# A change to a kernel

A Trainium2 kernel in raw Bass. Each change is traced through the code before it is run; then its result is given, and at the end why.

## The inputs

The reference program's inputs, by name, type and shape:

~~~text
L0_attn_x: float32 [16, 256, 128]
L0_attn_Wq: float32 [128, 128]
L0_attn_Wk: float32 [128, 128]
L0_attn_Wv: float32 [128, 128]
L0_attn_Wo: float32 [128, 128]
L0_ffn_Wr: float32 [8, 128]
L0_ffn_A: float32 [8, 64, 128]
L0_ffn_Bw: float32 [8, 128, 64]
L1_attn_Wq: float32 [128, 128]
L1_attn_Wk: float32 [128, 128]
L1_attn_Wv: float32 [128, 256]
L1_attn_Wg: float32 [128, 256]
L1_attn_Wo: float32 [256, 128]
L1_attn_gn_weight: float32 [64]
L1_ffn_Wqkv: float32 [6, 128, 3072]
L1_ffn_q_scale: float32 [6, 64]
L1_ffn_k_scale: float32 [6, 64]
L1_ffn_Wo: float32 [6, 1024, 128]
L1_ffn_ln_g: float32 [6, 128]
L1_ffn_ln_b: float32 [6, 128]
L1_ffn_W1: float32 [6, 128, 682]
L1_ffn_b1: float32 [6, 682]
L1_ffn_W2: float32 [6, 341, 128]
L1_ffn_b2: float32 [6, 128]
~~~

## The kernel

This version passes the check below. Parts that the changes do not touch are left out, as marked.

~~~python
from contextlib import ExitStack
import numpy as np
import concourse.bass as bass
from concourse import mybir
F32 = mybir.dt.float32
BF16 = mybir.dt.bfloat16
ALU = mybir.AluOpType
ACT = mybir.ActivationFunctionType
AX = mybir.AxisListType.X
P = 128
B, T, D = 16, 256, 128
PAD = 40
# ... lines 13 to 18 left out
PER = CH // T
# ... lines 20 to 26 left out
HALF = 8
# ... lines 28 to 46 left out
def passed(count):
    return count + 1
# ... lines 49 to 53 left out
def program(nc, h, out):
# ... lines 55 to 57 left out
    def sem(name):
        if name not in sems:
            sems[name] = nc.alloc_semaphore(name)
        return sems[name]
    xT = sb("xT", [P, B + 1, PAD + T])
# ... lines 63 to 65 left out
    norm = sb("norm", [P, B * T])
    logv = sb("logv", [P, B * T])
    eps_col = sb("eps_col", [P, 1])
    banks = nc.alloc_psum_tensor("banks", [P, 8, 512], F32)
# ... lines 70 to 97 left out
    with nc.Block() as block:
        @block.sync
        def _(sp):
# ... lines 101 to 103 left out
            for b in range(0, B, 4):
                load(xT[:, b:b + 4, PAD:], h["x"][:, b:b + 4, :])
# ... lines 106 to 114 left out
            for name in COUNTED:
                sp.sem_inc(sem(name), 1)
            sp.sem_inc(sem("m_residual"), NCH)
            sp.wait_ge(loaded, 16 * n_loads[0])
        @block.vector
        def _(dve):
            nc.vector.memset(xT[:, :, 0:PAD], 0.0)
            nc.vector.memset(xT[:, B, PAD:], 0.0)
            nc.vector.memset(mean_w[:], 1.0 / D)
            nc.vector.memset(eps_col[:], EPS)
    layer_norm(nc, sem, 0, xT, norm, logv, mean_w, eps_col, banks)
    head_attention(nc, sem, xT, norm, banks, ident, a_w, a_hm, a_mask)
    layer_norm(nc, sem, 1, xT, norm, logv, mean_w, eps_col, banks)
    experts(nc, sem, xT, norm, banks, ident, e_wr, e_a, e_b, e_spread, e_before)
    layer_norm(nc, sem, 2, xT, norm, logv, mean_w, eps_col, banks)
    retention(nc, sem, xT, norm, logv, banks, ident, eps_col, r_w, r_wv, r_wg, r_wo, r_gn, r_tab, r_decay, r_hm)
    layer_norm(nc, sem, 3, xT, norm, logv, mean_w, eps_col, banks)
    kept = sb("kept", [P, B, T])
    moved = sem("moved")
    with nc.Block() as block:
        @block.vector
        def _(dve):
            nc.vector.tensor_tensor(centre_w[:], ident[:], mean_w[:], ALU.subtract)
            for b in range(0, B, PER):
                nc.vector.tensor_copy(kept[:, b:b + PER, :], xT[:, b:b + PER, PAD:PAD + T]).then_inc(moved, 1)
        @block.scalar
        def _(act):
            for b in range(0, B, PER):
                act.wait_ge(moved, b // PER + 1)
                nc.scalar.activation(xT[:, b:b + PER, PAD:PAD + T],
                                     norm[:, b * T:(b + PER) * T].rearrange("p (b t) -> p b t", b=PER), ACT.Copy)
    layers(nc, sem, h, xT, norm, logv, banks, ident, mean_w, centre_w, eps_col, w_qk, w_v, w_o, w_base, w_scl, w_tab,
           w_mask, m_w1, m_w2, m_col)
    stored, summed = sem("stored"), sem("summed")
    with nc.Block() as block:
        @block.vector
        def _(dve):
            for b in range(0, B, PER):
                nc.vector.tensor_tensor(kept[:, b:b + PER, :], kept[:, b:b + PER, :], xT[:, b:b + PER, PAD:PAD + T],
                                        ALU.add).then_inc(summed, 1)
# ... lines 155 to 160 left out
def layer_norm(nc, sem, turn, xT, norm, logv, mean_w, eps_col, banks):
    mean_in, centred = sem("ln_mean"), sem("ln_centred")
    squared, var_in, logged = sem("ln_squared"), sem("ln_var"), sem("ln_logged")
    inverse, scaled = sem("ln_inverse"), sem("ln_scaled")
# ... lines 165 to 169 left out
    def stream(c):
        return xT[:, c * PER:(c + 1) * PER, PAD:PAD + T]
    with nc.Block() as block:
# ... lines 173 to 184 left out
        def _(dve):
            for c in range(NCH):
                dve.wait_ge(mean_in, passed(done + c + 1))
                nc.vector.tensor_tensor(of(chunk(norm, c)), stream(c), of(banks[:, c, :]), ALU.subtract)\
                    .then_inc(centred, 1)
            dve.wait_ge(centred, passed(done + NCH))
            for c in range(NCH):
                dve.wait_ge(inverse, passed(done + c + 1))
                nc.vector.tensor_tensor(chunk(norm, c), chunk(norm, c), chunk(logv, c), ALU.mult).then_inc(scaled, 1)
        @block.gpsimd
        def _(pool):
            for c in range(NCH):
                pool.wait_ge(centred, passed(done + c + 1))
                nc.gpsimd.tensor_tensor(chunk(logv, c), chunk(norm, c), chunk(norm, c), ALU.mult).then_inc(squared, 1)
        @block.scalar
        def _(act):
            for c in range(NCH):
                act.wait_ge(var_in, passed(done + c + 1))
                nc.scalar.activation(chunk(logv, c), banks[:, c, :], ACT.Ln, bias=eps_col[:]).then_inc(logged, 1)
            act.wait_ge(logged, passed(done + NCH))
            for c in range(NCH):
                nc.scalar.activation(chunk(logv, c), chunk(logv, c), ACT.Exp, scale=-0.5).then_inc(inverse, 1)
@scoped
def head_attention(nc, sem, sb, xT, norm, banks, ident, w, head_mask, mask):
    ROUNDS, LAG = 4, 3
    WIDE = 40
    xa = [sb(f"a_x{i}", [P, T]) for i in range(2)]
    kT = [sb(f"a_kT{i}", [P, T]) for i in range(2)]
    qm = [sb(f"a_qm{i}", [P, ROUNDS, T]) for i in range(2)]
    v = [sb(f"a_v{i}", [P, TILES, 4, ROUNDS * WIDE]) for i in range(2)]
    ones = sb("a_ones", [P, ROUNDS * WIDE])
    zeros = sb("a_zeros", [P, 256])
    sc = [sb(f"a_sc{i}", [P, 4, 3 * P]) for i in range(2)]
    pr = [sb(f"a_pr{i}", [P, 4, 3 * P]) for i in range(2)]
    prT = [sb(f"a_prT{i}", [P, 4, 3, P]) for i in range(2)]
    mx = [sb(f"a_mx{i}", [P, 2, 4]) for i in range(2)]
    rtotal = sb("a_rtotal", [P, T])
    oT = sb("a_oT", [P, T])
    S = {n: sem("a_" + n) for n in (
        "cleared xcopy proj qmasked vproj vtaken scored masked copied maxed centred0 centred1 exped turned "
        "taken valued logged inverse odone wo_done added").split()}
    def pipeline(eng, iteration):
        def one(j, k, b, live, more):
# ... lines 228 to 243 stand in the diff
        @block.gpsimd
        def _(pool):
            for i in range(2):
                nc.gpsimd.memset(v[i][:], 0.0).then_inc(S["cleared"], 1)
            def copy(b, k):
# ... lines 249 to 262 stand in the diff
                    nc.gpsimd.tensor_tensor(sc[c][:, :, 0:P], sc[c][:, :, 0:P],
                                            mx[c][:, 0].unsqueeze(2).broadcast_to([P, 4, P]), ALU.subtract)\
                        .then_inc(S["centred0"], 1)
            pipeline(pool, iteration)
        @block.tensor
        def _(pe):
            def project(b, k):
                pe.wait_ge(S["xcopy"], passed(b + 1))
                nc.tensor.matmul(banks[:, 6, 0:T], w[:, 0, :], xa[k][:], start=True, stop=True)
                nc.tensor.matmul(banks[:, 6, T:2 * T], w[:, 1, :], xa[k][:], start=True, stop=True)\
                    .then_inc(S["proj"], 1)
            def project_values(b, k):
                pe.wait_ge(S["qmasked"], passed(b + 1))
                pe.sem_inc(sem("gate"), 1)
                for t in range(TILES):
                    last = nc.tensor.matmul(banks[:, 6, t * P:(t + 1) * P], xa[k][:, t * P:(t + 1) * P], w[:, 2, :],
                                            start=True, stop=True)
                last.then_inc(S["vproj"], 1)
            def iteration(j, k, b, n, live, more):
                j2, j3 = (j - 2) % ROUNDS, (j - 3) % ROUNDS
                k3 = k if j == 3 else 1 - k
                def turn(part):
                    for s in range(4):
                        last = nc.tensor.transpose(banks[:, 4 + part % 2, s * P:(s + 1) * P],
# ... lines 287 to 292 stand in the diff
                    if live(1):
                        pe.wait_ge(S["copied"], passed(n(1)))
                    pe.sem_inc(sem("gate"), 1)
                    for t in range(TILES):
                        for s in range(4):
                            rows = slice(32 * s, 32 * s + 32)
                            last = nc.tensor.matmul(banks[:, s, t * P:t * P + (t + 1) * P],
# ... lines 300 to 305 stand in the diff
                    if live(3):
                        pe.wait_ge(S["taken"], passed(n(3) * 3))
                        pe.sem_inc(sem("gate"), 1)
                    turn(0)
                    turn(1)
                if live(3):
                    pe.wait_ge(S["taken"], passed(n(3) * 3))
                    if j3 == 0:
                        pe.wait_ge(S["vtaken"], passed((b if j == 3 else b - 1) + 1))
                        if live(7):
                            pe.wait_ge(S["odone"], passed(b if j == 3 else b - 1))
                        pe.sem_inc(sem("gate"), 1)
                        nc.tensor.matmul(banks[:, 7, :], zeros[:, 0:64].bitcast(BF16), zeros[:].bitcast(BF16),
                                         start=True, stop=False)
                    pe.sem_inc(sem("gate"), 1)
                    for t in range(TILES):
                        for add_up in range(2):
                            for s in range(4):
                                cols = slice(32 * j3, 32 * j3 + 32)
                                stationary = ones[:, cols] if add_up else v[k3][:, t, s, cols]
                                lo = T * add_up + P * t
                                last = nc.tensor.matmul(
                                    banks[32 * s:32 * s + 32, 7, lo:lo + (2 - t) * P], stationary,
# ... lines 329 to 340 stand in the diff
                    pe.sem_inc(sem("gate"), 1)
                    nc.tensor.matmul(banks[:, 6, 0:T], w[:, 3, :], oT[:], start=True, stop=True)\
                        .then_inc(S["wo_done"], 1)
                if live(2):
                    pe.wait_ge(S["taken"], passed(n(2) * 3 - 2))
                    pe.sem_inc(sem("gate"), 1)
                    turn(2)
            pe.wait_ge(S["cleared"], passed(5))
            project(0, 0)
            project_values(0, 0)
            pipeline(pe, iteration)
        @block.vector
        def _(dve):
            blocks = ones[:].rearrange("p (j x) -> p j x", x=WIDE)
# ... lines 355 to 366 stand in the diff
                    if live(3):
                        dve.wait_ge(S["centred0"], passed(n(3)))
# ... lines 369 to 378 stand in the diff
                    if live(2):
                        dve.wait_ge(S["exped"], passed(n(2)))
                    nc.vector.tensor_tensor(
                        sc[c][:].rearrange("p s (a k) -> p s a k", k=P)[:, :, 0::2],
# ... lines 383 to 391 stand in the diff
            nc.scalar.preload_act_table_set("natural_log_exp_and_others")
            def take_queries_keys(b, k):
                act.wait_ge(S["proj"], passed(b + 1))
                nc.scalar.activation(kT[k][:], banks[:, 6, T:2 * T], ACT.Copy)
                for r in range(ROUNDS):
                    last = nc.scalar.activation(qm[k][:, r, :], banks[:, 6, 0:T], ACT.Copy,
                                                scale=head_mask[:, r:r + 1])
                last.then_inc(S["qmasked"], 1)
            def take_values(b, k):
                act.wait_ge(S["vproj"], passed(b + 1))
                nc.scalar.activation(
                    v[k][:].rearrange("p t s (j x) -> p (t s) j x", x=WIDE)[:, :, :, 0:AD],
                    banks[:, 6, 0:TILES * P].rearrange("p (s j d) -> p s j d", j=ROUNDS, d=AD), ACT.Copy)\
                    .then_inc(S["vtaken"], 1)
            def invert(b):
                act.wait_ge(S["valued"], passed(b * ROUNDS))
                nc.scalar.activation(rtotal[:], banks[:, 7, T:2 * T], ACT.Ln).then_inc(S["logged"], 1)
                act.wait_ge(S["logged"], passed(b))
                nc.scalar.activation(rtotal[:], rtotal[:], ACT.Exp, scale=-1.0).then_inc(S["inverse"], 1)
            def iteration(j, k, b, n, live, more):
                j1, j2 = (j - 1) % ROUNDS, (j - 2) % ROUNDS
                def take(part):
                    act.wait_ge(S["turned"], passed(n(2) * 3 - 2 + part))
                    nc.scalar.activation(prT[j2 % 2][:].rearrange("p s a q -> p (s a q)")[:, part * 512:(part + 1) * 512],
                                         banks[:, 4 + part % 2, :], ACT.Copy).then_inc(S["taken"], 1)
                if live(2):
                    if live(4):
# ... lines 419 to 443 stand in the diff
            pipeline(act, iteration)
@scoped
def experts(nc, sem, sb, xT, norm, banks, ident, wr, ea, eb, spread, before):
    lg = sb("e_lg", [B, E])
    top = sb("e_top", [B, 1])
    ahead = sb("e_ahead", [B, E, E])
    ties = sb("e_ties", [B, E, E])
    rank = sb("e_rank", [B, E])
    ex = sb("e_ex", [B, E])
    tot = sb("e_tot", [B, 1])
    gates = sb("e_gates", [B, E])
    gT = sb("e_gT", [E, B])
    gcol = sb("e_gcol", [P, EC, B])
    bg = [sb(f"e_bg{i}", [P, EC, P]) for i in range(2)]
    wb = [sb(f"e_wb{i}", [P, P]) for i in range(2)]
    chain, on_pe, on_act = sem("e_chain"), sem("e_pe"), sem("e_act")
    gated, mixed, made, applied, added = (sem("e_gated"), sem("e_mixed"), sem("e_made"), sem("e_applied"),
                                          sem("e_added"))
    steps = [0]
    with nc.Block() as block:
        @block.tensor
        def _(pe):
            first = norm[:].rearrange("p (b t) -> p b t", b=B)[:, :, 0]
            nc.tensor.matmul(banks[0:B, 4, 0:E], first, wr[:], start=True, stop=True).then_inc(on_pe, 1)
            pe.wait_ge(on_act, 2)
            nc.tensor.transpose(banks[0:E, 5, 0:B], gates[:], ident[0:B, 0:B]).then_inc(on_pe, 1)
            pe.wait_ge(on_act, 3)
            for c in range(EC):
                last = nc.tensor.matmul(banks[:, 6, c * B:(c + 1) * B], spread[:, c * P:(c + 1) * P], gT[:],
                                        start=True, stop=True)
            last.then_inc(on_pe, 1)
            with pe.Fori(0, B // 2) as i:
                for k in range(2):
                    b = i * 2 + k
                    pe.wait_ge(gated, passed(b + 1))
                    pe.wait_ge(made, passed(i * 2))
                    for c in range(EC):
                        last = nc.tensor.matmul(banks[:, k, 0:P], ea[:, c, :], bg[k][:, c, :],
                                                start=(c == 0), stop=(c == EC - 1))
                    last.then_inc(mixed, 1)
                for k in range(2):
                    b = i * 2 + k
                    pe.wait_ge(made, passed(b + 1))
                    pe.wait_ge(added, passed(i * 2))
                    nc.tensor.matmul(banks[:, 2 + k, 0:T], wb[k][:], norm[:, bass.ds(b * T, T)],
                                     start=True, stop=True).then_inc(applied, 1)
        @block.vector
        def _(dve):
# ... lines 492 to 498 left out
            other, own = lg[:].unsqueeze(1).broadcast_to([B, E, E]), lg[:].unsqueeze(2).broadcast_to([B, E, E])
            link(nc.vector.tensor_tensor(ahead[:], other, own, ALU.is_gt))
            link(nc.vector.tensor_tensor(ties[:], other, own, ALU.is_equal))
            link(nc.vector.tensor_tensor(ties[:], ties[:], before[:], ALU.mult))
            link(nc.vector.tensor_tensor(ahead[:], ahead[:], ties[:], ALU.add))
            link(nc.vector.tensor_reduce(rank[:], ahead[:], AX, ALU.add))
            link(nc.vector.tensor_scalar(rank[:], rank[:], 2.0, None, ALU.is_lt))
            link(nc.vector.tensor_scalar(ex[:], lg[:], top[:], None, ALU.subtract))
            dve.wait_ge(on_act, 1)
            link(nc.vector.tensor_tensor(ex[:], ex[:], rank[:], ALU.mult))
            link(nc.vector.tensor_reduce(tot[:], ex[:], AX, ALU.add))
            link(nc.vector.reciprocal(tot[:], tot[:]))
            nc.vector.tensor_scalar(gates[:], ex[:], tot[:], None, ALU.mult).then_inc(on_act, 1)
# ... lines 512 to 515 left out
            with dve.Fori(0, B // 2) as i:
                for k in range(2):
                    b = i * 2 + k
                    dve.wait_ge(mixed, passed(i * 2))
                    nc.vector.tensor_tensor(bg[k][:], eb[:], gcol[:, :, bass.ds(b, 1)].broadcast_to([P, EC, P]),
                                            ALU.mult).then_inc(gated, 1)
                for k in range(2):
# ... lines 523 to 525 left out
                    nc.vector.tensor_tensor(wb[k][:], banks[:, k, 0:P], ident[:], ALU.add).then_inc(made, 1)
                for k in range(2):
                    b = i * 2 + k
                    dve.wait_ge(applied, passed(b + 1))
                    rows = xT[:, bass.ds(b, 1), PAD:PAD + T].rearrange("p b t -> p (b t)")
                    nc.vector.tensor_tensor(rows, rows, banks[:, 2 + k, 0:T], ALU.add).then_inc(added, 1)
# ... lines 532 to 536 left out
def retention(nc, sem, sb, xT, norm, spare, banks, ident, eps_col, w, wv, wg, wo, gn, tab, decay, head_mask):
    xa = sb("r_x", [P, T])
# ... lines 539 to 549 left out
    oT = sb("r_oT", [P, 2, T])
    xcopy, qk, vg, qktaken, rotated = sem("r_xcopy"), sem("r_qk"), sem("r_vg"), sem("r_qktaken"), sem("r_rotated")
# ... lines 552 to 554 left out
    gated, turned, took, wo_done, added = sem("r_gated"), sem("r_turned"), sem("r_took"), sem("r_wo"), sem("r_added")
    ready, kmasked = sem("r_ready"), sem("r_kmasked")
    def pipeline(eng, iteration):
        for i in range(2):
            iteration(i, i, lambda lag: lag <= i)
        with eng.Fori(1, B // 2) as half:
            for k in range(2):
                iteration(half * 2 + k, k, lambda lag: True)
        for i in range(B, B + 2):
            iteration(i, i % 2, lambda lag: lag > i - B)
    with nc.Block() as block:
        @block.gpsimd
        def _(pool):
            nc.gpsimd.memset(power[:], -0.5).then_inc(ready, 1)
            pool.wait_ge(ready, passed(1))
            def iteration(i, k, live):
                if live(0):
                    pool.wait_ge(vg, passed(i))
                    pool.sem_inc(sem("gate"), 1)
                    nc.gpsimd.tensor_copy(xa[:], norm[:, bass.ds(i * T, T)]).then_inc(xcopy, 1)
                    pool.wait_ge(rotated, passed(i + 1))
                    pool.wait_ge(scored, passed(i))
                    nc.gpsimd.tensor_tensor(km[:], rot[:, 1, :].unsqueeze(1).broadcast_to([P, RH, T]),
                                            head_mask[:].unsqueeze(2).broadcast_to([P, RH, T]), ALU.mult)\
# ... lines 579 to 584 left out
        def _(pe):
            def iteration(i, k, live):
                if live(0):
                    pe.wait_ge(xcopy, passed(i + 1))
# ... lines 589 to 591 left out
                    for j in range(4):
                        last = nc.tensor.matmul(banks[:, j % 2, (j // 2) * T:(j // 2 + 1) * T], w[:, j, :], xa[:],
# ... lines 594 to 596 left out
                    if live(2):
                        pe.wait_ge(added, passed(i - 2))
                    for t in range(TILES):
                        cols = slice(t * RH * RV, (t + 1) * RH * RV)
                        nc.tensor.matmul(banks[:, 2, cols], xa[:, t * P:(t + 1) * P], wv[:], start=True, stop=True)
                        last = nc.tensor.matmul(banks[:, 3, cols], xa[:, t * P:(t + 1) * P], wg[:],
# ... lines 603 to 640 left out
                if live(2):
# ... lines 642 to 644 left out
                    else:
                        pe.wait_ge(added, passed(i - 2))
                    for c in range(2):
                        last = nc.tensor.matmul(banks[:, 3, 0:T], wo[:, c, :], oT[:, c, :], start=(c == 0), stop=(c == 1))
                    last.then_inc(wo_done, 1)
            pipeline(pe, iteration)
        @block.vector
        def _(dve):
            def iteration(i, k, live):
                if live(0):
# ... lines 655 to 657 left out
                    nc.vector.tensor_tensor(rot[:].rearrange("p a t -> p (a t)"), banks[:, 0, :],
                                            tab[:, 0, :, :].rearrange("p a t -> p (a t)"), ALU.mult).then_inc(qktaken, 1)
                    nc.vector.tensor_tensor(rot2[:].rearrange("p a t -> p (a t)"), banks[:, 1, :],
                                            tab[:, 1, :, :].rearrange("p a t -> p (a t)"), ALU.mult).then_inc(qktaken, 1)
                    dve.wait_ge(qktaken, passed(i * 2 + 2))
                    nc.vector.tensor_tensor(rot[:], rot[:], rot2[:], ALU.add).then_inc(rotated, 1)
                o = osb[1 - k]
                if live(1):
                    dve.wait_ge(squared, passed(i))
                    dve.wait_ge(inv, passed(i - 1))
                    nc.vector.tensor_reduce(ss[:], osq[:], AX, ALU.add).then_inc(sums, 1)
                    dve.wait_ge(sums, passed(i))
                    nc.vector.tensor_scalar(ss[:], ss[:], 1.0 / RV, EPS, ALU.mult, ALU.add).then_inc(ssum, 1)
                    if live(2):
                        dve.wait_ge(turned, passed(i - 2))
                    nc.vector.tensor_tensor(o[:], banks[:, 7, :].rearrange("p (h d) -> p h d", d=RV),
                                            gn[:].unsqueeze(1).broadcast_to([P, TILES * RH, RV]), ALU.mult)\
                        .then_inc(weighted, 1)
                if live(0):
                    dve.wait_ge(scored, passed(i + 1))
                    nc.vector.tensor_tensor(att[:, :, 0:2, :].rearrange("p h a q -> p h (a q)"),
                                            banks[:, 4:6, :].rearrange("p b (h q) -> p (b h) q", q=T),
                                            decay[:], ALU.mult).then_inc(decayed, 1)
                    nc.vector.tensor_tensor(att[:, :, 2, :], banks[:, 6, :].rearrange("p (h q) -> p h q", q=P),
                                            decay[:, :, 0:P], ALU.mult).then_inc(decayed, 1)
                if live(1):
                    dve.wait_ge(inv, passed(i))
                    dve.wait_ge(weighted, passed(i))
                    nc.vector.tensor_tensor(o[:], o[:], rs[:].unsqueeze(2).broadcast_to([P, TILES * RH, RV]),
                                            ALU.mult).then_inc(scaled, 1)
                    dve.wait_ge(scaled, passed(i))
                    nc.vector.tensor_tensor(o[:].rearrange("p h d -> p (h d)"), o[:].rearrange("p h d -> p (h d)"),
                                            g[1 - k][:].rearrange("p t n -> p (t n)"), ALU.mult).then_inc(gated, 1)
                if live(2):
                    dve.wait_ge(wo_done, passed(i - 1))
                    rows = xT[:, bass.ds(i - 2, 1), PAD:PAD + T].rearrange("p b t -> p (b t)")
                    nc.vector.tensor_tensor(rows, rows, banks[:, 3, 0:T], ALU.add).then_inc(added, 1)
            pipeline(dve, iteration)
        @block.scalar
        def _(act):
            def iteration(i, k, live):
                if live(0):
# ... lines 700 to 704 left out
                    nc.scalar.activation(v[k][:].rearrange("p t n -> p (t n)"), banks[:, 2, :], ACT.Copy)\
# ... lines 706 to 711 left out
                if live(2):
                    act.wait_ge(turned, passed(i - 1))
                    nc.scalar.activation(oT[:].rearrange("p c t -> p (c t)"), banks[:, 0, :], ACT.Copy).then_inc(took, 1)
            pipeline(act, iteration)
@scoped
def layers(nc, sem, sb, h, xT, spare0, spare1, banks, ident, mean_w, centre_w, eps_col, wqk, wv, wo, base, scl, tab,
           mask, w1, w2, col):
    N = B * STEPS
    LAG = 4
# ... lines 721 to 733 left out
    mx = [sb(f"w_mx{i}", [P, HALF]) for i in range(2)]
# ... lines 735 to 739 left out
    def slot(buf, i, rows=P):
        return buf[0:rows, i * CH:(i + 1) * CH]
# ... lines 742 to 746 left out
    S = {n: sem("w_" + n) for n in (
        "weights mlp_weights shifted0 shifted1 fused fused_taken0 fused_taken1 qk q_squared k_squared k_rotated q_rotated sums "
        "guarded logged rnorm added normed turned q_turned k_turned u_made u_taken edged scored masked maxed centred "
        "exped totalled total_logged inverse weighted p_turned p_taken valued y_taken y_turned residual ready tabled").split()}
    M = {n: sem("m_" + n) for n in (
        "early shifted centred squared var logged inverse scaled normed up gelued made down residual").split()}
# ... lines 753 to 755 left out
    def tiles(layer, j, seq, lag):
        return layer * TILES * B + seq * TILES + (j - lag + 1) // 2
    def pipeline(eng, layer, iteration):
        def one(j, seq, live):
            iteration(j, seq, lambda lag: layer * N + seq * STEPS + (j - lag + 1), live)
        for j in range(STEPS):
            one(j, 0, lambda lag: lag <= j)
        with eng.Fori(1, B) as seq:
            for j in range(STEPS):
                one(j, seq, lambda lag: True)
        for j in range(LAG):
            one(j, B, lambda lag: lag > j)
# ... lines 768 to 781 left out
    with nc.Block() as block:
        @block.sync
        def _(sp):
            with sp.Fori(0, DEPTH) as layer:
                sp.wait_ge(M["residual"], finished(layer, 0))
                sp.sem_inc(sem("gate"), 1)
                for dst, name in ((w1, "m_w1"), (w2, "m_w2"), (col, "m_col")):
                    sp.dma_start(dst[:], h[name][bass.ds(layer, 1)].squeeze(0)).then_inc(S["mlp_weights"], 16)
                sp.wait_ge(S["u_made"], passed((layer + 1) * N * 2))
                sp.sem_inc(sem("gate"), 1)
                sp.wait_ge(S["tabled"], passed(layer + 1))
                sp.sem_inc(sem("gate"), 1)
                load_window_weights(sp, S["weights"], h, (layer + 1) % DEPTH, wqk, wv, wo, scl)
        @block.gpsimd
        def _(pool):
# ... lines 797 to 800 left out
            pool.sem_inc(sem("gate"), 1)
            def one_layer(layer):
                def shift_chunk(c, k):
                    pool.wait_ge(S["residual"], passed(layer * B * TILES + 2 * TILES * (c + 1)))
                    pool.wait_ge(M["centred"], passed(layer * NCH + c - 1))
                    pool.sem_inc(sem("gate"), 1)
                    made = (layer * (NCH - 2) + c - 2) * 2
                    for rows, back in ((slice(0, 64), 0), (slice(64, P), 1)):
                        nc.gpsimd.tensor_copy(xm[k][rows, :].rearrange("p (b t) -> p b t", b=PER),
                                              xT[rows, bass.ds(c * PER, PER), PAD - back:PAD - back + T])\
                            .then_inc(M["shifted"], 1)
                        pool.wait_ge(M["shifted"], passed(made + 1 + back))
                        pool.sem_inc(sem("gate"), 1)
                def iteration(j, seq, n, live):
                    j2 = (j - 2) % STEPS
                    def add(i, name):
                        pool.wait_ge(S[name], passed(n(0) * 2))
                        v1 = t1[j % 2][:, i * C:(i + 1) * C].rearrange("p (h s d) -> p h s d", s=2, d=WD // 2)
                        v2 = t2[j % 2][:, i * C:(i + 1) * C].rearrange("p (h s d) -> p h s d", s=2, d=WD // 2)
                        nc.gpsimd.tensor_tensor(v1, v1, v2[:, :, ::-1, :], ALU.add).then_inc(S["added"], 1)
                    if live(0):
                        add(1, "k_rotated")
                    if live(2) and j2 < 2:
# ... lines 824 to 826 left out
                        pool.sem_inc(sem("gate"), 1)
                        nc.gpsimd.tensor_copy(edge[j2][:], us[j2][:, NWIN - 1]).then_inc(S["edged"], 1)
                    if live(0):
                        add(0, "q_rotated")
                        pool.wait_ge(S["rnorm"], passed(n(0)))
                        pool.wait_ge(S["added"], passed(n(0) * 2))
                        for i in range(2):
                            v1 = t1[j % 2][:, i * C:(i + 1) * C].rearrange("p (h d) -> p h d", d=WD)
                            nc.gpsimd.tensor_tensor(v1, v1, rn[j % 2][:, i * HALF:(i + 1) * HALF].unsqueeze(2)
                                                    .broadcast_to([P, HALF, WD]), ALU.mult).then_inc(S["normed"], 1)
                    if live(2):
                        pool.wait_ge(S["inverse"], passed(n(2)))
                        p = pr[j % 2]
                        nc.gpsimd.tensor_tensor(p[:], p[:], rl[j % 2][:].unsqueeze(1).unsqueeze(3)
                                                .broadcast_to([P, 2, HALF, WIN]), ALU.mult).then_inc(S["weighted"], 1)
# ... lines 842 to 848 left out
        def _(pe):
            def fuse(turn, part):
                for par in range(2):
                    if part == 1:
                        pe.wait_ge(S["fused_taken0"], passed(turn * 2 + par + 1))
                        pe.sem_inc(sem("gate"), 1)
                    rows = slice(64 * par, 64 * par + 64)
                    for g in range(NPAIR):
                        last = nc.tensor.matmul(fused_bank(par)[:, g], wv[rows, part * NPAIR + g, :],
                                                wo[rows, part * NPAIR + g, :], start=True, stop=True)
                    last.then_inc(S["fused"], 1)
            def one_layer(layer):
                done = layer * NCH
                def centre(c, k, early=False):
# ... lines 863 to 871 left out
                    pe.sem_inc(sem("gate"), 1)
                    nc.tensor.matmul(banks[:, XC, :], centre_w[:], xm[k], start=True, stop=True).then_inc(M["centred"], 1)
                def variance(c):
                    pe.wait_ge(M["squared"], passed(done + c + 1))
                    pe.sem_inc(sem("gate"), 1)
                    nc.tensor.matmul(banks[:, VAR, :], mean_w[:], squares, start=True, stop=True).then_inc(M["var"], 1)
                def up(c, k, m, early=False):
# ... lines 879 to 883 left out
                    pe.sem_inc(sem("gate"), 1)
# ... lines 885 to 888 left out
                def down(c, k):
                    pe.wait_ge(M["residual"], finished(layer, c - 1))
                    for m in range(MG):
                        pe.wait_ge(M["made"], passed((done + c) * MG + m + 1))
                        pe.sem_inc(sem("gate"), 1)
# ... lines 894 to 896 left out
                def iteration(j, seq, n, live):
# ... lines 898 to 901 left out
                    def project(i):
                        nc.tensor.matmul(banks[:, i, :], x[:], wqk[:, i * INNER + hh * C:i * INNER + (hh + 1) * C],
                                         start=True, stop=True).then_inc(S["qk"], 1)
                    def turn(i):
                        pe.wait_ge(S["normed"], passed((n(1) - 1) * 2 + i + 1))
                        pe.sem_inc(sem("gate"), 1)
# ... lines 908 to 912 left out
                    def values(a):
                        if live(1) or a:
                            pe.wait_ge(S["u_taken"], passed((n(0) - 1) * 2 + a))
                        pe.sem_inc(sem("gate"), 1)
# ... lines 917 to 925 left out
                    def turn_probabilities():
# ... lines 927 to 929 left out
                        pe.sem_inc(sem("gate"), 1)
# ... lines 931 to 934 left out
                    def apply_probabilities():
# ... lines 936 to 944 left out
                        pe.sem_inc(sem("gate"), 1)
# ... lines 946 to 962 left out
                    def scores():
# ... lines 964 to 967 left out
                        pe.sem_inc(sem("gate"), 1)
                        tk, hk = j1 // 2, j1 % 2
                        for par in range(2):
                            rows = slice(64 * par, 64 * par + 64)
                            bank = banks[:, 5 + par, 0:2 * P].rearrange("p (a g r) -> p g a r", a=2, r=WIN)
                            for g in range(NPAIR):
                                for w in range(NWIN):
                                    lo = tk * P + WIN * w
                                    last = nc.tensor.matmul(
                                        bank[WIN * w:WIN * (w + 1), g],
                                        qT[j1 % 2][rows, g, WIN * w:WIN * (w + 1)],
                                        kT[rows, hk * NPAIR + g, lo:lo + 2 * WIN].rearrange("p (a r) -> p a r", r=WIN),
                                        start=True, stop=True)
                        last.then_inc(S["scored"], 1)
                    if live(0):
# ... lines 983 to 989 left out
                        pe.sem_inc(sem("gate"), 1)
                        project(1)
# ... lines 992 to 1001 left out
                    if live(0):
                        if live(1):
                            pe.wait_ge(S["q_rotated"], passed((n(0) - 1) * 2))
                        pe.sem_inc(sem("gate"), 1)
                        project(0)
# ... lines 1007 to 1010 left out
                    if live(4) and j % 2 == 1:
                        pe.wait_ge(S["y_taken"], passed(tiles(layer, j, seq, 4)))
                        pe.sem_inc(sem("gate"), 1)
# ... lines 1014 to 1042 left out
                pe.sem_inc(sem("gate"), 1)
# ... lines 1044 to 1047 left out
                pe.sem_inc(sem("gate"), 1)
# ... lines 1049 to 1059 left out
        def _(dve):
            def tables():
                nc.vector.tensor_tensor(tab[:], base[:], scl[:].unsqueeze(1).broadcast_to([P, 2 * TILES, 2 * WD]),
                                        ALU.mult).then_inc(S["tabled"], 1)
# ... lines 1064 to 1067 left out
            def one_layer(layer):
                done = layer * NCH
                def normalise(c, k):
                    dve.wait_ge(M["inverse"], passed(done + c + 1))
                    nc.vector.tensor_tensor(nm[k], banks[:, XC, :], scales, ALU.mult).then_inc(M["scaled"], 1)
                    dve.wait_ge(M["scaled"], passed(done + c + 1))
                    nc.vector.tensor_scalar(nm[k], nm[k], col[:, 0:1], col[:, 1:2], ALU.mult, ALU.add)\
                        .then_inc(M["normed"], 1)
                def hidden(c, k, m):
                    dve.wait_ge(M["gelued"], passed((done + c) * MG + m + 1))
                    nc.vector.scalar_tensor_tensor(out=hid[k][m], in0=banks[0:MC, UP[(k + m) % 2][0], :],
                                                   scalar=b1(m, 0), in1=gel[m], op0=ALU.add, op1=ALU.mult)\
                        .then_inc(M["made"], 1)
                def add_chunk(c, k):
                    dve.wait_ge(M["down"], passed(done + c + 1))
                    rows = xT[:, bass.ds(c * PER, PER), PAD:PAD + T]
                    nc.vector.scalar_tensor_tensor(
                        out=rows, in0=banks[:, DOWN[k], :].rearrange("p (b t) -> p b t", b=PER),
                        scalar=col[:, 2:3], in1=rows, op0=ALU.add, op1=ALU.add).then_inc(M["residual"], 1)
                def iteration(j, seq, n, live):
                    t, j2 = j // 2, (j - 2) % STEPS
                    tail = not live(0)
                    def rotate(i, name):
                        src = banks[:, i, :].rearrange("p (h d) -> p h d", d=WD)
                        for cs, dst in ((0, t1), (1, t2)):
                            nc.vector.tensor_tensor(
                                dst[j % 2][:, i * C:(i + 1) * C].rearrange("p (h d) -> p h d", d=WD), src,
                                tab[:, 2 * t + cs, i * WD:(i + 1) * WD].unsqueeze(1).broadcast_to([P, HALF, WD]),
                                ALU.mult).then_inc(S[name], 1)
                    if live(2):
                        dve.wait_ge(S["scored"], passed(n(2)))
                        score = banks[:, 5:7, 0:2 * P].rearrange("p b (a n) -> p b a n", a=2)
                        nc.vector.tensor_tensor(score, score, mask[:, j2 // 2].unsqueeze(1).broadcast_to([P, 2, 2, P]),
                                                ALU.add).then_inc(S["masked"], 1)
                        dve.wait_ge(S["masked"], passed(n(2)))
                        heads = banks[:, 5:7, 0:2 * P].rearrange("p b (a g r) -> p b g a r", a=2, r=WIN)
                        nc.vector.tensor_reduce(mx[j2 % 2][:], heads, mybir.AxisListType.XY, ALU.max)\
                            .then_inc(S["maxed"], 1)
                        dve.wait_ge(S["maxed"], passed(n(2)))
                        if live(4):
                            dve.wait_ge(S["p_turned"], passed(n(4)))
                        for par in range(2):
                            nc.vector.tensor_tensor(
                                pr[j2 % 2][:, :, par * NPAIR:(par + 1) * NPAIR].rearrange("p a g r -> p g a r"),
                                heads[:, par], mx[j2 % 2][:, par * NPAIR:(par + 1) * NPAIR].unsqueeze(2).unsqueeze(3)
                                .broadcast_to([P, NPAIR, 2, WIN]), ALU.subtract).then_inc(S["centred"], 1)
# ... lines 1114 to 1122 left out
                    if live(4) and j % 2 == 1:
                        dve.wait_ge(S["y_turned"], passed(tiles(layer, j, seq, 4)))
                        lo = PAD + (j // 2) * P
                        rows = xT[:, bass.ds(seq - 1, 1), lo:lo + P].rearrange("p b t -> p (b t)")
                        nc.vector.tensor_tensor(rows, rows, banks[:, 7, P:2 * P], ALU.add).then_inc(S["residual"], 1)
                    if live(0):
                        nc.vector.tensor_reduce(ss[j % 2][:], sq[:].rearrange("p a h d -> p (a h) d"), AX, ALU.add)\
                            .then_inc(S["sums"], 1)
                    if live(2):
                        dve.wait_ge(S["exped"], passed(n(2)))
                        nc.vector.tensor_reduce(tot[j2 % 2][:], pr[j2 % 2][:].rearrange("p a h r -> p h a r"),
                                                mybir.AxisListType.XY, ALU.add).then_inc(S["totalled"], 1)
# ... lines 1135 to 1165 left out
        def _(act):
            def take_fused(turn):
                for par in range(2):
                    act.wait_ge(S["fused"], passed(turn * 4 + par + 1))
                    nc.scalar.activation(fused_weights(par, 0), fused_bank(par), ACT.Copy).then_inc(S["fused_taken0"], 1)
            def one_layer(layer):
# ... lines 1172 to 1176 left out
                def invert(c):
# ... lines 1178 to 1181 left out
                    nc.scalar.activation(scales, logs, ACT.Exp, scale=-0.5).then_inc(M["inverse"], 1)
# ... lines 1183 to 1188 left out
                def shift(t, seq):
                    src = xT[:, bass.ds(seq, 1), :].rearrange("p b t -> p (b t)")
                    lo = PAD + t * P
                    for rows, back in ((slice(0, 64), 0), (slice(64, P), 1)):
                        nc.scalar.activation(xs[t][rows, :], src[rows, lo - back:lo - back + P], ACT.Copy)\
                            .then_inc(S[f"shifted{t}"], 1)
                def shift_chunk(c):
                    act.wait_ge(S["residual"], passed(layer * B * TILES + 2 * TILES * (c + 1)))
                    for rows, back in ((slice(0, 64), 0), (slice(64, P), 1)):
                        nc.scalar.activation(xm[c][rows, :].rearrange("p (b t) -> p b t", b=PER),
                                             xT[rows, c * PER:(c + 1) * PER, PAD - back:PAD - back + T], ACT.Copy)\
                            .then_inc(M["early"], 1)
                def iteration(j, seq, n, live):
                    j1, j2 = (j - 1) % STEPS, (j - 2) % STEPS
                    tail = not live(0)
                    def values(a):
# ... lines 1205 to 1207 left out
                        nc.scalar.activation(us[j][:, 2 * a:2 * a + 2].rearrange("p w a n -> p (w a n)"),
                                             banks[:, 2, :], ACT.Copy).then_inc(S["u_taken"], 1)
# ... lines 1210 to 1217 left out
                    if live(1):
                        act.wait_ge(S["turned"], passed(n(1) * 2 - 1))
                        nc.scalar.activation(qT[j1 % 2][:].rearrange("p g q -> p (g q)"), banks[:, 3, :], ACT.Copy)\
# ... lines 1221 to 1225 left out
                    if live(1):
                        hk, lo = j1 % 2, WIN + (j1 // 2) * P
                        act.wait_ge(S["turned"], passed(n(1) * 2))
                        nc.scalar.activation(kT[:, hk * NPAIR:(hk + 1) * NPAIR, lo:lo + P],
                                             banks[:, 4, :].rearrange("p (g k) -> p g k", k=P), ACT.Copy)\
                            .then_inc(S["k_turned"], 1)
                    if live(3):
                        act.wait_ge(S["p_turned"], passed(n(3)))
                        nc.scalar.activation(prT[:].rearrange("p g q -> p (g q)"), banks[:, 3, :], ACT.Copy)\
# ... lines 1235 to 1253 left out
                    if live(2):
# ... lines 1255 to 1257 left out
                        nc.scalar.activation(rl[j2 % 2][:], tot[j2 % 2][:], ACT.Exp, scale=-1.0).then_inc(S["inverse"], 1)
# ... lines 1259 to 1269 left out
                    if live(3) and j % 2 == 0:
                        act.wait_ge(S["valued"], passed(n(3)))
                        nc.scalar.activation(ysb[:], banks[:, 7, 0:P], ACT.Copy).then_inc(S["y_taken"], 1)
# ... lines 1273 to 1299 left out
def load_window_weights(sp, weights, h, layer, wqk, wv, wo, scl):
    def of(name):
        return h[name][bass.ds(layer, 1)] if not isinstance(layer, int) else h[name][layer:layer + 1]
# ... lines 1303 to 1305 left out
    sp.dma_start(scl[:], of("w_scl").broadcast_to([P, 2 * WD])).then_inc(weights, 16)
def arranged(x, **w):
# ... lines 1308 to 1330 left out
    both = np.stack([cos, sin], 1)
# ... lines 1332 to 1350 left out
    t["w_mask"] = np.broadcast_to(m, (P, TILES, 2, NPAIR, WIN)).reshape(P, TILES, 2, P).astype(f)
# ... lines 1352 to 1379 left out
~~~

## The check

Each version is built for the chip and then run in the instruction-level simulator with its race detector on. The run must end, and the outputs must be finite and agree with the reference within bounds. A version can fail by a data race, a semaphore race, a deadlock, NaN or inf, wrong values, a read of memory that it has not written, or a refusal by the build. The simulator fills memory that was never written with NaN and refuses most reads of bytes that still belong to an earlier tile.

## Change 1, to the kernel above

~~~diff
--- before.py
+++ after.py
@@ -228,16 +228,16 @@
             iteration(j, k, b, lambda lag: b * ROUNDS + (j - lag + 1), live, more)
         for b in range(2):
             for j in range(ROUNDS):
-                one(j, b, b, lambda lag: lag <= b * ROUNDS + j, True)
+                one(j, b, b, lambda lag: lag <= b * ROUNDS + j, 2)
         with eng.Fori(1, B // 2 - 1) as i:
             for k in range(2):
                 for j in range(ROUNDS):
-                    one(j, k, i * 2 + k, lambda lag: True, True)
+                    one(j, k, i * 2 + k, lambda lag: True, 2)
         for b in range(B - 2, B):
             for j in range(ROUNDS):
-                one(j, b % 2, b, lambda lag: True, b < B - 1)
+                one(j, b % 2, b, lambda lag: True, B - 1 - b)
         for j in range(ROUNDS):
-            one(j, 0, B, lambda lag: lag > j, False)
+            one(j, 0, B, lambda lag: lag > j, 0)
     def columns(buf):
         return buf.rearrange("p s k -> p (s k)")
     with nc.Block() as block:
@@ -249,14 +249,11 @@
                 pool.wait_ge(S["vproj"], passed(b - 1))
                 pool.sem_inc(sem("gate"), 1)
                 nc.gpsimd.tensor_copy(xa[k][:], norm[:, bass.ds(b * T, T)]).then_inc(S["xcopy"], 1)
-            nc.gpsimd.tensor_copy(xa[0][:], norm[:, 0:T]).then_inc(S["xcopy"], 1)
+            for b in range(2):
+                nc.gpsimd.tensor_copy(xa[b][:], norm[:, b * T:(b + 1) * T]).then_inc(S["xcopy"], 1)
             def iteration(j, k, b, n, live, more):
-                if more and j == 0:
-                    if live(3):
-                        copy(b + 1, 1 - k)
-                    else:
-                        nc.gpsimd.tensor_copy(xa[1 - k][:], norm[:, (b + 1) * T:(b + 2) * T])\
-                            .then_inc(S["xcopy"], 1)
+                if more == 2 and j == 2:
+                    copy(b + 2, k)
                 if live(1):
                     c = (j - 1) % 2
                     pool.wait_ge(S["maxed"], passed(n(1) * 2 - 1))
@@ -287,6 +284,10 @@
                                                    columns(pr[j2 % 2])[:, (4 * part + s) * P:(4 * part + s + 1) * P],
                                                    ident[:])
                     last.then_inc(S["turned"], 1)
+                if more and j == 1:
+                    if live(5):
+                        pe.wait_ge(S["added"], passed(b - 1))
+                    project(b + 1, 1 - k)
                 if live(0):
                     if j == 0:
                         pe.wait_ge(S["qmasked"], passed(b + 1))
@@ -300,6 +301,8 @@
                                                     qm[k][rows, j, t * P:(t + 1) * P], kT[k][rows, 0:(t + 1) * P],
                                                     start=True, stop=True)
                     last.then_inc(S["scored"], 1)
+                if more and j == 3:
+                    project_values(b + 1, 1 - k)
                 if live(2):
                     pe.wait_ge(S["exped"], passed(n(2)))
                     pe.sem_inc(sem("gate"), 1)
@@ -329,12 +332,6 @@
                                     prT[j3 % 2][:, s, 0:2, :] if t == 0 else prT[j3 % 2][:, s, 2, :],
                                     start=False, stop=(j3 == ROUNDS - 1 and t == 1 and add_up == 1))
                     last.then_inc(S["valued"], 1)
-                if more and j == 1:
-                    if live(5):
-                        pe.wait_ge(S["added"], passed(b - 1))
-                    project(b + 1, 1 - k)
-                if more and j == 2:
-                    project_values(b + 1, 1 - k)
                 if live(4) and j == 3:
                     pe.wait_ge(S["odone"], passed(b))
                     pe.wait_ge(S["vtaken"], passed(b + 2 if more else B))
@@ -355,12 +352,11 @@
             nc.vector.memset(blocks[:, :, 0:AD], 1.0).then_inc(S["cleared"], 1)
             nc.vector.memset(blocks[:, :, AD:WIDE], 0.0).then_inc(S["cleared"], 1)
             nc.vector.memset(zeros[:], 0.0).then_inc(S["cleared"], 1)
+            def add(b, k):
+                dve.wait_ge(S["wo_done"], passed(b + 1))
+                rows = xT[:, bass.ds(b, 1), PAD:PAD + T].rearrange("p b t -> p (b t)")
+                nc.vector.tensor_tensor(rows, rows, banks[:, 6, 0:T], ALU.add).then_inc(S["added"], 1)
             def iteration(j, k, b, n, live, more):
-                if live(4) and j == 3:
-                    dve.wait_ge(S["inverse"], passed(b))
-                    if live(8):
-                        dve.wait_ge(S["wo_done"], passed(b - 1))
-                    nc.vector.tensor_tensor(oT[:], banks[:, 7, 0:T], rtotal[:], ALU.mult).then_inc(S["odone"], 1)
                 if live(1):
                     c = (j - 1) % 2
                     dve.wait_ge(S["masked"], passed(n(1)))
@@ -369,10 +365,8 @@
                     nc.vector.tensor_reduce(mx[c][:, 0], sc[c][:, :, 0:P], AX, ALU.max).then_inc(S["maxed"], 1)
                     dve.wait_ge(S["copied"], passed(n(1)))
                     nc.vector.tensor_reduce(mx[c][:, 1], sc[c][:, :, P:3 * P], AX, ALU.max).then_inc(S["maxed"], 1)
-                    dve.wait_ge(S["maxed"], passed(n(1) * 2))
-                    nc.vector.tensor_tensor(sc[c][:, :, P:3 * P], sc[c][:, :, P:3 * P],
-                                            mx[c][:, 1].unsqueeze(2).broadcast_to([P, 4, 2 * P]), ALU.subtract)\
-                        .then_inc(S["centred1"], 1)
+                if j == 0 and live(8):
+                    add(b - 2, k)
                 if live(0):
                     c = j % 2
                     dve.wait_ge(S["scored"], passed(n(0)))
@@ -383,9 +377,18 @@
                         banks[:, 0:4, 0:3 * P].rearrange("p s (a k) -> p s a k", k=P)[:, :, 0::2],
                         mask[:].unsqueeze(1).unsqueeze(1).broadcast_to([P, 4, 2, P]), ALU.add).then_inc(S["masked"], 1)
                 if live(4) and j == 3:
-                    dve.wait_ge(S["wo_done"], passed(b))
-                    rows = xT[:, bass.ds(b - 1, 1), PAD:PAD + T].rearrange("p b t -> p (b t)")
-                    nc.vector.tensor_tensor(rows, rows, banks[:, 6, 0:T], ALU.add).then_inc(S["added"], 1)
+                    dve.wait_ge(S["inverse"], passed(b))
+                    if live(8):
+                        dve.wait_ge(S["wo_done"], passed(b - 1))
+                    nc.vector.tensor_tensor(oT[:], banks[:, 7, 0:T], rtotal[:], ALU.mult).then_inc(S["odone"], 1)
+                if live(1):
+                    c = (j - 1) % 2
+                    dve.wait_ge(S["maxed"], passed(n(1) * 2))
+                    nc.vector.tensor_tensor(sc[c][:, :, P:3 * P], sc[c][:, :, P:3 * P],
+                                            mx[c][:, 1].unsqueeze(2).broadcast_to([P, 4, 2 * P]), ALU.subtract)\
+                        .then_inc(S["centred1"], 1)
+                if j == 3 and not live(0):
+                    add(b - 1, 1 - k)
             pipeline(dve, iteration)
         @block.scalar
         def _(act):
@@ -419,25 +422,25 @@
                         act.wait_ge(S["valued"], passed(n(4)))
                     take(0)
                     take(1)
+                if live(0):
+                    act.wait_ge(S["masked"], passed(n(0)))
+                    nc.scalar.activation(sc[j % 2][:, :, P:2 * P], banks[:, 0:4, P:2 * P], ACT.Copy)\
+                        .then_inc(S["copied"], 1)
                 if live(1):
                     act.wait_ge(S["centred0"], passed(n(1)))
                     act.wait_ge(S["centred1"], passed(n(1)))
                     nc.scalar.activation(columns(pr[j1 % 2]), columns(sc[j1 % 2]), ACT.Exp, scale=A_SCALE)\
                         .then_inc(S["exped"], 1)
-                if live(0):
-                    act.wait_ge(S["masked"], passed(n(0)))
-                    nc.scalar.activation(sc[j % 2][:, :, P:2 * P], banks[:, 0:4, P:2 * P], ACT.Copy)\
-                        .then_inc(S["copied"], 1)
-                if live(2):
-                    take(2)
-                if more and j == 1:
-                    take_queries_keys(b + 1, 1 - k)
-                if more and j == 2:
-                    take_values(b + 1, 1 - k)
                 if live(3) and j == 2:
                     if live(7):
                         act.wait_ge(S["odone"], passed(b - 1))
                     invert(b)
+                if live(2):
+                    take(2)
+                if more and j == 0:
+                    take_queries_keys(b + 1, 1 - k)
+                if more and j == 2:
+                    take_values(b + 1, 1 - k)
             act.wait_ge(S["cleared"], passed(5))
             take_queries_keys(0, 0)
             take_values(0, 0)
~~~

### Trace

1. Hunks in order.
- Pipeline: `more` becomes 2, `B - 1 - b` or 0.
- Pool: two initial copies into `xa[0]` and `xa[1]`; then `copy(b + 2, k)` at j=2 (`xcopy`, `vproj`).
- PE: `project(b + 1, 1 - k)` moves from the end of j=1 to before the scores of j=1. `project_values` moves from the end of j=2 to after the scores of j=3. Both write bank 6.
- DVE: the add into `xT` becomes `add`, run at j=0 for b-2 and in the tail. The `oT` product and the `centred1` subtraction move later.
- ACT: the copy goes before the exp, `invert` before `take(2)`, and `take_queries_keys` goes to j=0. `take_values` stays at j=2.

2. `more`. Sequences 0..13 get 2, b=14 gets 1, b=15 and the tail get 0. `copy(b + 2, k)` runs for b=0..13, so it fills 2..15. The truthy tests still run `project` for 1..15. `passed(b + 2 if more else B)` gives B at b=14 and after. The counts close.

3. Pool copy. Does `copy(b + 2, k)` overwrite an `xa[k]` still in use? Called with b+2, `pool.wait_ge(S["vproj"], passed(b - 1))` asks for b+1 value projections, which includes sequence b. `project(b)` precedes it on PE, and the Trainium skill states that matmuls complete in program order. At b=0 this asks for one, made by the prologue's `project_values(0, 0)`. Closed. The two initial copies write fresh buffers and wait only on what precedes them in the block.

4. Deadlock through ACT j=0. `take_queries_keys(b + 1, 1 - k)` waits for `proj` = b+2, made at PE j=1. To reach it PE finishes j=0, whose last wait, `passed(n(2) * 3 - 2)` on `taken`, is met by `take(0)` earlier in ACT j=0. PE then waits `added` for b-1, which DVE's `add(b - 2, k)` gives at j=0 once `wo_done` is b-1, made at PE j=3 of b-1. At b=1 it is `passed(0)`, met by the initial increment. No cycle.

5. Deadlock through ACT j=2. `take_values(b + 1, 1 - k)` waits for `vproj` from PE j=3. That PE trip first needs `copied` of head j=2, which ACT increments earlier in j=2. `qmasked` = b+2 came at ACT j=0. Also, `invert(b)` before `take(2)` needs `valued` = 4b, and PE issues those values after `turn(1)` and before `turn(2)`, which waits only for `take(0)`. No cycle.

6. DVE at j=3. The `oT` product waits `inverse` = b, made at ACT j=2 before `take_values`. PE's output projection waits `odone` = b and `vtaken` = b+2; the latter follows `project_values` in the same PE trip. `add` counts: b=2 adds sequence 0, up to b=15 adding 13; the tail adds 14 at j=0 and 15 at j=3. Sixteen increments, in order. Closed.

7. Buffer reuse on ACT. `kT[1 - k]` and `qm[1 - k]` were last read by the scores of b-1, which precede `project(b + 1)` on PE; `proj` therefore orders their overwriting. `v[1 - k]` was last read by the values at PE j=2, before `project_values` at j=3; `vproj` orders that. Closed.

8. Bank 6, steady state. Users are `project`, `take_queries_keys`, `project_values`, `take_values`, the output projection and `add`. For b=2, j=1, `project(3)` waits `added` = 1. The earlier `take_values(2)` ran at ACT j=2 of b=1, and PE waited `vtaken` = 3 at j=3 of b=1 before the output projection. Ordered. For b=1, `project(2)` follows PE's j=0 wait on `copied` = 4; ACT made that at j=3 of b=0, after `take_values(1, 1)`. Ordered.

9. Bank 6, first trip: what orders `project(1, 1)` after ACT's `take_values(0, 0)`? PE runs `project(0, 0)`, then `project_values(0, 0)`, which waits `qmasked` one and increments `vproj`. ACT runs `take_queries_keys(0, 0)`, then `take_values(0, 0)`, which waits `vproj` and reads `banks[:, 6, 0:TILES * P]`, incrementing `vtaken`.

10. PE then enters b=0, j=0. `qmasked` one is already met, and that increment precedes `take_values`. `if live(1)` is false (1 <= 0), so no `copied` wait; `live(2)` and `live(3)` are false. Only the scores into banks 0..3 are issued. At j=1 the moved line comes first: `live(5)` is 5 <= 1, false, so no `added` wait. `project(1, 1)` waits only `passed(2)` on `xcopy`, that is, two Pool copies, and Pool now issues both straight after its memsets. It then writes `banks[:, 6, 0:T]`.

11. Does any other edge cover it? In the old order the scores of j=1 came before `project(1, 1)` and waited `copied` for n(1)=1. ACT's in-order copy at j=0 follows `take_values(0, 0)`, so that wait covered the bank 6 read. Now that wait comes after the write. `vtaken` is first awaited by PE at j=3. The `gate` increments are not waits. Pool's two copies depend on nothing from ACT. Thus PE's write of bank 6 and ACT's read of the same columns have no order between them.

12. Can timing hide it? PE may spend a while on the scores, but that is not a semaphore edge. The Trainium skill says engines synchronise only through semaphores, and that a TensorE write with a ScalarE read on one bank and quadrant at once is a collision. A race detector needs only the missing order.

13. Ranking. Steady-state counts and waits close, and no deadlock was found. The missing edge at b=0, j=1 exists on every schedule, right at the start of the attention block. The forecast is a data race on PSUM bank 6 between `project(1, 1)` on PE and `take_values(0, 0)` on ACT.

Verdict before the run: it fails with a data race (chance of passing: 4 in 100).

### Result

The version failed with a data race.

~~~text
PsumBankConflict: PSUM bank conflict (core 0): Activation READ(banks) and the earlier PE WRITE(banks) both use PSUM bank 6, partitions 0-31, and nothing orders them: the earlier instruction is PE instruction #30 and engine Activation is only synchronized with PE instructions through #20.
Prior Instruction I-478 :  PE Matmult out=[dt.float32@banks_set+3328:[[4096, 128], [1, 256]]] in=[dt.float32@a_x1_set:[[256, 128], [1, 256]], dt.float32@a_w_set+128:[[512, 128], [1, 128]]] start_tensor_calc=True stop_tensor_calc=True tile_size=(128, 128) tile_position=(0, 0)  update:S[a_proj]++1
Current Instruction I-2130 : ACT Activation wait:S[a_vproj]>=2 out=[dt.float32@a_v0_set:[[1280, 128], [40, 32], [1, 8]]] in=[dt.float32@banks_set+3072:[[4096, 128], [1, 256]], 0, 1, 0] func=ActivationFunctionType.Copy  update:S[a_vtaken]++1
~~~

## Trying a fix

Steps 9 to 11 found it: I-478 is the second matmul of `project(1, 1)`, its output at 3328 in bank 6; I-2130 is `take_values(0, 0)`, reading from 3072, after `vproj` 2. PE must await `vtaken` before any `project`, leaving the moved order intact.

~~~diff
--- before.py
+++ after.py
@@ -288,4 +288,5 @@
                     if live(5):
                         pe.wait_ge(S["added"], passed(b - 1))
+                    pe.wait_ge(S["vtaken"], passed(b + 1))
                     project(b + 1, 1 - k)
                 if live(0):
~~~

For b=0 the wait asks for `vtaken` 2, which `take_values(0, 0)` gives before ACT enters its pipeline; later it asks for the values taken at j=2 of the previous sequence. Both lie ahead of the `proj` that ACT awaits at j=0, so no cycle arises. ACT alone increments `vtaken`, so no count becomes ambiguous. The remaining risk is a second race that the first stop hid; bank 6, `oT` and the tail counts close on recount. Chance of passing: 88 in 100.

The patched version passed the check.

The passing run confirms that the patch cures the fault; it was not run on a chip. "before any `project`" is too wide: only `project(1, 1)` lacked the order. From b=1 on, the `copied` wait at j=0 already follows the take, so an `else` under `live(5)` would do. The patch adds only the order of `project(1, 1)` after `take_values(0, 0)`; every move of the change stands. "ACT alone increments `vtaken`" likely omits SP's `COUNTED` increment: the names in `COUNTED` are left out, but without one such increment the wait for 2 at b=0 could not be met.

## Why change 1 failed

The deciding rule, that TensorE and ScalarE may not use one PSUM bank and quadrant unordered, is on the Trainium skill's PSUM page, and it holds for disjoint columns too. Before the change, the `copied` wait of the j=1 scores protected these lines. By that page an overlap raises an error and mostly gives the reader wrong data; by the code, a late read would get the new projection. So values can be wrong on a chip.

The trace in hindsight. Steps 10 and 11 decided it, and both hold. Step 10 quotes the first matmul of `project(1, 1)`, in the columns that ACT reads; the message names the second, in columns T:2T of the same bank. The patched version settles, in the simulator, that the counts, waits and moved ACT and DVE work of steps 2 to 7 close. Its new wait runs on each trip that has a `project`, so it does not test by themselves the bank 6 orders of `project` after `take_values` in step 8; those rest on the code, which bears them out.

To carry over. When an instruction that reuses a PSUM bank is moved ahead of another block, list the waits in that block which ordered the bank's previous users on other engines, and check the first trip, where `live(...)` switches off the other waits.
